# A change to a kernel

A Trainium2 kernel in raw Bass. Each change is traced through the code before it is run; then its result is given, and at the end why.

## The inputs

The reference program's inputs, by name, type and shape:

~~~text
x: float32 [4, 1024, 1024]
ctx_1024: float32 [4, 1024, 512]
L0_attn_w_qkv: float32 [1024, 3072]
L0_attn_w_out: float32 [1024, 1024]
L0_xattn_Wq: float32 [128, 512]
L0_xattn_bq: float32 [128]
L0_xattn_Wk: float32 [128, 512]
L0_xattn_bk: float32 [128]
L0_ffn_select_weight: float32 [8, 1024, 8]
L0_ffn_select_mean_diff: float32 [8, 1024]
L0_ffn_imp_center: float32 [8]
L0_ffn_imp_slope: float32 [8]
L0_ffn_lora_update: float32 [8, 1024, 8]
L0_ffn_lora_degen: float32 [8, 1024, 8]
L0_ffn_bias_w: float32 [8, 1024]
L0_ffn_debias_w: float32 [8, 1024]
~~~

## The kernel

This version passes the check below. Parts that the changes do not touch are left out, as marked.

~~~python
from contextlib import ExitStack
import concourse.bass as bass
from concourse import mybir
F32 = mybir.dt.float32
F32R = mybir.dt.float32r
BF16 = mybir.dt.bfloat16
F16 = mybir.dt.float16
I32 = mybir.dt.int32
ALU = mybir.AluOpType
ACT = mybir.ActivationFunctionType
AX_X = mybir.AxisListType.X
P = 128
BATCH, SEQ, DM = 4, 1024, 1024
HEADS, HD = 16, 64
PAIRS = HEADS // 2
TB = SEQ // P
KC = DM // P
CTX, CD = 512, 128
CC = CTX // P
CQ = SEQ // 4
EXPERTS, SEL, LOW = 8, 8, 8
FW = EXPERTS * SEL + EXPERTS * LOW + EXPERTS
GK = EXPERTS * LOW + EXPERTS
HALF = 512
EPS = 1e-5
PARTS = 4
UP_X, UP_A = 2.0 ** 10, 2.0 ** 14
NORM = 2.0 ** -24
Q_OUT = 2.0 ** -17
O_OUT = 2.0 ** -14
MASKED = -2.0 ** 110
LEAST = 2.0 ** -40
PE_BODY = """
    S2 P000+ P001+ P002+ S3 P003+ P010+ M1- S4 P011+ P012+ P013+ P100+ S5 P101+ P102+ P103+ P110+ M0 S6 WC++
    P111+ P112+ P113+ S7 P200+ P201+ P202+ P203+ P210+ P211+ P212+ S0+ S1+ P213+
"""
DVE_BODY = """
    X0 L70- L71- CL21 R0 X1 L00 L01 X2 R1 WL2+ L10 R2 X3 CL00+ L11 R3 OL1- X4 L20 L21 L30 L31 R4 CL01+
    X5 L40 L41 R5 CL10+ X6 OL0 WC++ L50 L51 R6 WL0++ CL11+ L60 L61 X7 WL1++ R7 CL20+
"""
ACT_BODY = """
# ... lines 42 to 44 left out
POOL_BODY = """
    WH2+ H00 H01 H10 H11 H20 H21 H30 H31 H40 H41 H50 H51 WH0++ H60 H61 WH1++ H70 H71
"""
SP_BODY = """
    WD2+ T0 T1 WS2+ T2 T3 T4 WD0++ T5 T6 WS0++ WS1++ WD1++ T7 V+
"""
PE_TAIL = """
# ... lines 52 to 56 left out
DVE_TAIL = """
# ... lines 58 to 66 left out
ACT_TAIL = """
# ... lines 68 to 72 left out
POOL_TAIL = """
# ... lines 74 to 78 left out
SP_TAIL = """
# ... lines 80 to 84 left out
PE_START = """
# ... lines 86 to 88 left out
DVE_START = """
# ... lines 90 to 92 left out
ACT_START = """
    AX0+ AX1+ AX2+ WN0+ AX3+ WN1+ AX4+ WN2+ AX5+ AX6+ AX7+ CH00+ CH10+ CH20+ CH01+ WN0++ WN1++ CH11+ WN2++ CH21+ WI0+++ WI1+++
"""
POOL_START = """
    AS0+ AS1+ AH0+ AS2+ AH1+ AS3+ AH2+ AS4+ AH3+ WH0+ AS5+ AH4+ WH1+ AS6+ AH5+ WH2+ AS7+ AH6+ AH7+ CF WH0++ WH1++
"""
SP_START = """
# ... lines 100 to 102 left out
ONCE = {
    ("DVE", 2, "R3"): "SM", ("PE", 2, "S5"): "SC1", ("DVE", 2, "X5"): "SC1",
}
for pair, at, row in ((0, "T0", (0, 1, 2)), (0, "T4", (3,)), (0, "T5", (4,)), (0, "T6", (5,)),
                      (1, "T1", (6,)), (1, "T2", (7,)), (1, "T3", (8,)), (1, "T5", (9,)), (1, "T6", (10,)),
                      (1, "T7", (11,))):
    ONCE["SP", pair, at] = " ".join(f"SI{e:02d}" for e in row)
for e, (pair, at) in enumerate([(n, at) for n in (0, 1) for n, at in (
        (n, "E41"), (n, "E51"), (n, "E61"), (n, "E71"), (n + 1, "E11"), (n + 1, "E21"))]):
# ... lines 112 to 125 left out
def steps(text):
    order = []
    for word in text.split():
        name = word.rstrip("+-")
        kind = name.rstrip("0123456789")
        order.append((kind, tuple(int(c) for c in name[len(kind):]), word.count("+") - word.count("-")))
    return order
def decoder_layer(nc, x, w_qkv, w_out, ctx_t, w_ctx, b_ctx, w_ffn, v_ffn, w_up, center, slope, out):
    es = ExitStack()
    with es:
        def sem(name):
            return es.enter_context(nc.semaphore(name))
        def sems(names):
            return [sem(n) for n in names.split()]
        def sb(stack, name, shape, dt=F32):
            return stack.enter_context(nc.sbuf_tensor(name, shape, dt))
        ident = sb(es, "ident", [P, P])
        ident_bf = sb(es, "ident_bf", [P, P], BF16)
        mask_bf = sb(es, "mask_bf", [P, P], BF16)
        ffn16 = sb(es, "ffn16", [P, 2, KC, FW], F16)
        up_hi = sb(es, "up_hi", [GK, DM], F32R)
        up_lo = sb(es, "up_lo", [GK, DM], F32R)
        ffn_c = sb(es, "ffn_c", [P, FW])
        center_b = sb(es, "center_b", [P, EXPERTS])
        slope_b = sb(es, "slope_b", [P, EXPERTS])
        rank = sb(es, "rank", [P, EXPERTS])
        sizes = sb(es, "sizes", [P, 104])
        squares, power, up_w, back = sizes[:, 0:36], sizes[:, 36:63], sizes[:, 63:90], sizes[:, 90:101]
        neg_half, bias_c = sizes[:, 101:102], sizes[:, 102:104]
        c_out, c_ffn, c_ffn2 = (back[:, PAIRS + i:PAIRS + i + 1] for i in range(3))
        bn1, bn2, bn3 = (sb(es, f"bn{s}", [P, 2, 2, 6]) for s in (1, 2, 3))
        mv1, mv2, mv3 = (sb(es, f"mv{s}", [P, TB, 2]) for s in (1, 2, 3))
        ve1, ve2, ve3 = (sb(es, f"ve{s}", [P, TB]) for s in (1, 2, 3))
        rs1, rs2, rs3 = (sb(es, f"rs{s}", [P, TB]) for s in (1, 2, 3))
        sh1, sh2, sh3 = (sb(es, f"sh{s}", [P, TB]) for s in (1, 2, 3))
        peak, low, den, den_s, rden = (sb(es, n, [P, 2, 2 * TB]) for n in ("peak", "low", "den", "den_s", "rden"))
        c_peak, c_low, c_den, c_den_s, c_rden = (
# ... lines 163 to 167 left out
        o16 = r2[:, :].rearrange("p (t s k q) -> p t s k q", t=TB, s=2, k=KC)
        x1 = r2[:, :].bitcast(F32).rearrange("p (t d) -> p t d", t=TB)
        pt = r3[:, :]
        at = r3[:, :].rearrange("p (s k q) -> p s k q", s=2, k=KC)
# ... lines 172 to 180 left out
        vn = sb(es, "vn", [P, 2, 2, TB, P], F16)
        xh3 = vn[:, 1, :, :, :].rearrange("p s k d -> p s (k d)")
        probs0 = sb(es, "probs0", [P, 2 * SEQ])
        cn = xh1 = probs0[:, :].bitcast(F16).rearrange("p (s h d) -> p s h d", s=2, h=2)
        probs1 = sb(es, "probs1", [P, 2 * SEQ])
        probs = [probs0, probs1]
        pn = sb(es, "pn", [P, 2, 4 * SEQ], F16)
        xn2 = pn[:, 0, 0:2 * SEQ].bitcast(F32)
        xh2 = pn[:, 0, 2 * SEQ:4 * SEQ].rearrange("p (h d) -> p h d", h=2)
        t2 = pn[:, 1, :].rearrange("p (s h k t) -> p s h k t", s=2, h=2, k=KC)
        with ExitStack() as s1:
            sel_u = sb(s1, "sel_u", [P, EXPERTS * SEL])
            sel_sq = sb(s1, "sel_sq", [P, EXPERTS * SEL])
            g8 = sb(s1, "g8", [P, 12, EXPERTS])
            g1 = sb(s1, "g1", [P, 8])
            low_h = sb(s1, "low_h", [P, 2, GK])
            lt_hi = sb(s1, "lt_hi", [GK, P], F32R)
            lt_lo = sb(s1, "lt_lo", [GK, P], F32R)
        w_raw = sb(es, "w_raw", [P, 2, KC * P])
        x_res = w_raw
        ctx_raw = w_raw[:, :, :].rearrange("p s (c d) -> p s c d", c=CC)
        with ExitStack() as s2:
            wc_raw = sb(s2, "wc_raw", [P, 2, CC, CD])
            wc_hi = sb(s2, "wc_hi", [P, 2, CC, CD], F32R)
            wc_lo = sb(s2, "wc_lo", [P, 2, CC, CD], F32R)
        w16 = sb(es, "w16", [P, 3, 2, KC, P], F16)
        with ExitStack() as s3:
            qk_hi = sb(s3, "qk_hi", [P, 2, SEQ], F32R)
            qk_lo = sb(s3, "qk_lo", [P, 2, SEQ], F32R)
        with ExitStack() as s4:
            ffn_raw = sb(s4, "ffn_raw", [P, KC, FW])
            vec_raw = sb(s4, "vec_raw", [P, KC, 2 * EXPERTS])
            ffn_prod = sb(s4, "ffn_prod", [P, KC, FW])
            up_raw = sb(s4, "up_raw", [GK, DM])
            ones = sb(s4, "ones", [P, P])
        xn3 = sb(es, "xn3", [P, 2, DM])
        t3 = sb(es, "t3", [P, 2, 2, KC, P], F16)
        wo_raw = xn3[:, 0, :]
# ... lines 219 to 221 left out
        w_pairs = nc.dram_tensor("w_pairs", (3 * PAIRS, P, 2 * KC * P), F16).ap()
        wo_pairs = nc.dram_tensor("wo_pairs", (P, 2, KC, DM), F16).ap()
        ps_s = es.enter_context(nc.psum_tensor("ps_s", [P, 2, DM], F32))
        ps_p = es.enter_context(nc.psum_tensor("ps_p", [P, 2, HALF], F32))
        ps_o = es.enter_context(nc.psum_tensor("ps_o", [P, 2, HALF], F32))
        set_in, set_cst, set_prod, set_mm, set_free, set_split, set_hi = sems(
            "set_in set_cst set_prod set_mm set_free set_split set_hi")
        scan_in = [sem(f"scan_in{s}") for s in range(3)]
        scan_ok, own_ok, own_turn, own_step, own_up, grp_part, grp_turn, grp_step, grp_ok, up_o_ok = sems(
# ... lines 231 to 246 left out
        b_bn, b_mv, b_ve, b_rs, b_sh, b_xn, b_hi, b_lo, t2_in = sems("b_bn b_mv b_ve b_rs b_sh b_xn b_hi b_lo t2_in")
        d_bn, d_mv, d_ve, d_rs, d_sh, d_xn, d_hi, d_lo, t3_in = sems("d_bn d_mv d_ve d_rs d_sh d_xn d_hi d_lo t3_in")
        k_in, kh_ok, kl_ok, jh_ok, j_ok, g_mm, qh_ok, ql_ok = sems(
            "k_in kh_ok kl_ok jh_ok j_ok g_mm qh_ok ql_ok")
# ... lines 251 to 254 left out
        out_mm, x1_ok, xm_ok, x2_ok = sems("out_mm x1_ok xm_ok x2_ok")
        f_mm, f_step, f_z, f_e, f_w, f_g, f_x, l_turn, lt_ok, ll_ok, u_mm, y_ok, y_out = sems(
            "f_mm f_step f_z f_e f_w f_g f_x l_turn lt_ok ll_ok u_mm y_ok y_out")
        bodies = {e: steps(t) for e, t in zip("PE DVE ACT POOL SP".split(),
                                              (PE_BODY, DVE_BODY, ACT_BODY, POOL_BODY, SP_BODY))}
# ... lines 260 to 263 left out
        OF_PAIR = set("WI WN WC WD WS WH WL P CH CL V S X E H L T R M OH OL".split())
        def walk(engine, attend, rest):
            for kind, args, off in starts[engine]:
                if kind in OF_PAIR:
                    attend(kind, args, off - 1)
                else:
                    rest(kind, args, 0)
            for n in range(BATCH * PAIRS):
                b, p = divmod(n, PAIRS)
                for kind, args, off in (tails if p == PAIRS - 1 else bodies)[engine]:
                    if kind in OF_PAIR:
                        m = n + off
                        if p == 0 and off == 0 and kind in ("CH", "CL"):
                            continue
                        if m // PAIRS == b or p == PAIRS - 1 and 0 <= m < BATCH * PAIRS:
                            attend(kind, args, m)
                    elif b + off < BATCH:
                        rest(kind, args, b + off)
                    if off == 0:
                        for once, which, _ in steps(ONCE.get((engine, n, kind + "".join(map(str, args))), "")):
                            rest(once, which, n // PAIRS)
        def rows(j):
            return slice(HD * j, HD * j + HD)
        def half(h):
            return slice(h * HALF, (h + 1) * HALF)
        def block_of(t):
            return slice(t * P, (t + 1) * P)
        def scores(q):
            base = HALF * (q % 2) if q < PARTS else 0
            return slice(base, base + (q + 1) * P)
        def turn_of(n, t, h):
            return 6 * n + (3 * h + t if n == 0 else 2 * t + h)
        def proj_bank(n, t, h):
            return ps_s[:, 0, half(turn_of(n, t, h) % 2)] if n % PAIRS == 0 else ps_p[:, h, :]
        def raw(n, t):
            if n == 0 or n == 1 and t == 2:
                return first_raw[:, 3 if n else t, :]
            return w_raw[:, t, :] if t < 2 else xn3[:, 1, :]
        def x_in(T):
            return x1[:, T, :] if T < TB else c_probs[:, T % 2, :]
        def junk(n):
            return pt[:, 8 * SEQ:9 * SEQ].rearrange("p (t d) -> p t d", t=TB) if n < 2 else o16[:, :, 0, PAIRS - 1, :]
        def sum_of(n, t):
            c = 8 * t + n if n < 4 or t < 2 else 32 + n - 4
            return squares[:, c:c + 1]
        def scan_sum(e):
            c = 24 + e if e < 8 else 12 + e
            return squares[:, c:c + 1]
        def scale(n, t):
            return up_w[:, 3 * n + t:3 * n + t + 1]
        def sc(n):
            return back[:, n % PAIRS:n % PAIRS + 1]
        def ctx_bank(t):
            return ps_o[:, 1, t * CQ:(t + 1) * CQ]
        def out_bank(i):
            return ps_p[:, :, :].rearrange("p h d -> p (h d)") if i < 2 else ps_s[:, i % 2, :]
        def norm3(i):
            return xn3[:, i % 3, :] if i % 3 < 2 else w_raw[:, 1, :]
        def qk_part(n, t, s, cols):
            return qk16[n % 2][:, (2 * t + s) * SEQ + cols.start:(2 * t + s) * SEQ + cols.stop]
        def pn_part(q, j, s, width):
            at0 = (2 * j + s) * width
            return pn[:, q % 2, at0:at0 + width]
        def probs_part(q, j, width):
            return probs[q % 2][:, j * SEQ:j * SEQ + width]
        def room(q):
            g, i = divmod(q, PARTS)
            return (28 * i, 28) if g else (76 + 12 * i, 12)
        def turned(q):
            at0 = room(q)[0] * P
            return pt[:, at0:at0 + 4 * (q + 1) * P].rearrange("p (a q) -> p a q", q=P)
        def keys_of(g, j, s, kb):
            q, a = max(kb, PARTS * g), 2 * j + s
            at0, step = room(q)
            return bass.AP(pt.tensor, pt.offset + (at0 + a * (q + 1) + kb) * P,
                           [pt.ap[0], [(step + a) * P, PARTS * g + PARTS - q], [1, P]])
        def heads_out(g, s, p):
            return o16[:, PARTS * g:PARTS * g + PARTS, s, p, :]
        def heads_bank(g):
            return ps_o[:, g, :].rearrange("p (t q) -> p t q", q=P)
        with nc.Block() as block:
            @block.sync
            def _(sp):
# ... lines 347 to 386 left out
                def constants():
                    sp.dma_start(ffn_raw[:, :, :], w_ffn.rearrange("(k p) c -> p k c", p=P)).then_inc(set_in, 16)
                    sp.dma_start(vec_raw[:, :, :], v_ffn.rearrange("(k p) c -> p k c", p=P)).then_inc(set_in, 16)
                    sp.dma_start(up_raw[:, :], w_up).then_inc(set_in, 16)
                    sp.dma_start(center_b[:, :], center.broadcast_to([P, EXPERTS])).then_inc(set_in, 16)
                    sp.dma_start(slope_b[:, :], slope.broadcast_to([P, EXPERTS])).then_inc(set_in, 16)
                    sp.dma_start(bias_c[:, :], b_ctx).then_inc(set_in, 16)
                def rest(kind, a, b):
# ... lines 395 to 405 left out
                    T = TB * b + i
# ... lines 407 to 440 left out
                    elif kind == "JI":
# ... lines 442 to 445 left out
                        else:
                            sp.wait_ge(y_ok, TB * b)
                        sp.dma_start(ctx_raw[:, i % 2, :, :], ctx_t[b, :, :, i * CQ:(i + 1) * CQ]).then_inc(j_in[i % 2], 16)
                    elif kind == "RI":
# ... lines 450 to 466 left out
                    elif kind == "TT":
                        sp.wait_ge(d_lo, T + 1)
                        if i >= 2:
                            sp.wait_ge(f_mm, T - 1)
                        sp.dma_start_transpose(t3[:, i % 2, :, :, :].rearrange("p s k t -> p (s k) t"),
                                               xh3.rearrange("p s d -> p (s d)")).then_inc(t3_in, 16)
                    elif kind == "YO":
                        sp.wait_ge(y_ok, T + 1)
                        sp.dma_start(out[b, i], x1[:, i, :]).then_inc(y_out, 16)
                walk("SP", attend, rest)
                sp.wait_ge(set_in, 96)
                sp.wait_ge(y_out, 16 * TB * BATCH)
            @block.tensor
            def _(pe):
                def three(ps, lhs, rhs, ks, start=True, stop=True):
                    for k in ks:
                        (lh, ll), (rh, rl) = lhs(k), rhs(k)
                        pe.matmul(ps, lh, rh, start=start and k == ks[0], stop=False)
                        pe.matmul(ps, lh, rl, start=False, stop=False)
                        mm = pe.matmul(ps, ll, rh, start=False, stop=stop and k == ks[-1])
                    return mm
                def attend(kind, a, n):
                    b, p = divmod(n, PAIRS)
                    if kind == "P":
                        t, h, part = a
                        m = turn_of(n, t, h)
                        if part == 0:
# ... lines 494 to 505 left out
                            if p == 1 and t == 0 and b > 0:
                                pe.wait_ge(y_ok, TB * b)
                        mm = three(proj_bank(n, t, h), lambda c: (w16[:, t, 0, c, :], w16[:, t, 1, c, :]),
                                   lambda c: (xt[:, 0, c, half(h)], xt[:, 1, c, half(h)]),
# ... lines 510 to 512 left out
                    elif kind == "WC":
# ... lines 514 to 516 left out
                        if n == 0:
                            pe.wait_ge(set_cst, 2)
                        else:
                            pe.wait_ge(own_up, n)
# ... lines 521 to 573 left out
                def constants():
                    pe.wait_ge(set_prod, 1)
                    pe.wait_ge(set_cst, 1)
                    for k in range(KC):
                        mm = pe.matmul(ps_p[:, 0, 0:FW], ones[:, :], ffn_prod[:, k, :], start=k == 0, stop=k == KC - 1)
                    mm.then_inc(set_mm, 1)
                def rest(kind, a, b):
                    if kind == "SC":
                        j, = a
                        pe.wait_ge(grp_part, j + 1)
                        if j == 0:
                            pe.wait_ge(set_free, 1)
                            pe.transpose(ps_p[:, 0, 0:P], part_max[:, 0:1].broadcast_to([P, P]),
                                         ident[:, :]).then_inc(grp_turn, 1)
                        else:
                            pe.wait_ge(o_ok, 4)
                            pe.wait_ge(own_up, 4)
                            for t in range(2):
                                mm = pe.transpose(ps_o[:, 1, block_of(t)], part_max[:, 1 + t:2 + t].broadcast_to([P, P]),
                                                  ident[:, :])
                            mm.then_inc(grp_turn, 1)
                        return
# ... lines 596 to 599 left out
                    T = TB * b + i
# ... lines 601 to 610 left out
                    elif kind == "N":
# ... lines 612 to 616 left out
                        for t in range(2):
                            mm = three(ps_p[:, t, :], lambda c: (qk_hi[:, 0, block_of(i)], qk_lo[:, 0, block_of(i)]),
                                       lambda c: (qk_hi[:, 1, half(t)], qk_lo[:, 1, half(t)]), [0])
                        mm.then_inc(n_mm, 1)
# ... lines 621 to 647 left out
                                pe.wait_ge(x2_ok, T - 1)
                        mm = three(ps_s[:, i % 2, half(h)], lambda c: (t2[:, i % 2, 0, c, :], t2[:, i % 2, 1, c, :]),
                                   lambda c: (at[:, 0, c, half(h)], at[:, 1, c, half(h)]), list(range(KC)))
                        if h == 1:
                            mm.then_inc(xm_ok, 1)
                    elif kind == "F":
                        pe.wait_ge(t3_in, 16 * (T + 1))
                        if T > 0:
                            pe.wait_ge(f_g, T)
                        three(ps_o[:, 0, 0:FW], lambda c: (t3[:, i % 2, 0, c, :], t3[:, i % 2, 1, c, :]),
                              lambda c: (ffn16[:, 0, c, :], ffn16[:, 1, c, :]), list(range(KC))).then_inc(f_mm, 1)
                    elif kind == "D":
                        pe.wait_ge(f_g, T + 1)
                        if T > 0:
                            pe.wait_ge(ll_ok, T)
                        pe.transpose(ps_o[0:GK, 1, 0:P], low_h[:, i % 2, :], ident[:, :]).then_inc(l_turn, 1)
                    elif kind == "U":
                        pe.wait_ge(ll_ok, T + 1)
                        if i == 0:
                            pe.wait_ge(ce_ok, TB * (b + 1))
                        else:
                            pe.wait_ge(y_ok, T)
                        for t in range(2):
                            mm = three(ps_p[:, t, :], lambda c: (lt_hi[:, :], lt_lo[:, :]),
                                       lambda c: (up_hi[:, half(t)], up_lo[:, half(t)]), [0])
                        mm.then_inc(u_mm, 1)
                walk("PE", attend, rest)
            @block.scalar
            def _(act):
                def attend(kind, a, n):
                    b, p = divmod(n, PAIRS)
                    if kind == "CH":
# ... lines 680 to 687 left out
                        else:
                            if n > 0:
                                act.wait_ge(v_in, 16 * n)
                            to = vt16[:, 0, half(h)]
                        act.activation(to, proj_bank(n, t, h), ACT.Copy, scale=Q_OUT).then_inc(ch_ok, 1)
                    elif kind == "WI":
                        t, = a
# ... lines 695 to 719 left out
                    elif kind == "OH":
# ... lines 721 to 724 left out
                        if n == 0:
                            act.wait_ge(a_lo, TB)
                        act.activation(heads_out(g, 0, p), heads_bank(g), ACT.Copy, scale=O_OUT).then_inc(oh_ok, 1)
                def rest(kind, a, b):
                    if kind == "SN":
# ... lines 730 to 737 left out
                    T = TB * b + i
# ... lines 739 to 742 left out
                    elif kind == "KH":
                        act.wait_ge(k_in, 16 * (b + 1))
                        act.activation(wc_hi[:, :, :, :], wc_raw[:, :, :, :], ACT.Copy).then_inc(kh_ok, 1)
                    elif kind == "JH":
                        act.wait_ge(j_in[i % 2], 16 * (2 * b + i // 2 + 1))
                        if i > 0:
                            act.wait_ge(g_mm, 8 * b + 2 * i)
                        else:
                            act.wait_ge(s_ok, TB * (PAIRS * (b + 1) - 1))
                        act.activation(ctx_hi[:, :, :], ctx_raw[:, i % 2, :, :], ACT.Copy).then_inc(jh_ok, 1)
                    elif kind == "QH":
                        act.wait_ge(g_mm, 8 * b + 2 * i + 2)
# ... lines 755 to 759 left out
                    elif kind == "CE":
# ... lines 761 to 763 left out
                        else:
                            act.wait_ge(n_lo, T - 1)
                        act.activation(c_probs[:, i % 2, :], ps_p[:, :, :].rearrange("p h d -> p (h d)"), ACT.Exp,
                                       bias=c_low[:, i:i + 1], scale=1.0, accum_out=c_den[:, i:i + 1]).then_inc(ce_ok, 1)
                    elif kind == "LX":
                        act.wait_ge(b_sh, T + 1)
                        if i > 0:
                            act.wait_ge(b_lo, T)
                        else:
                            for s in range(2):
                                act.wait_ge(t_in[s], 16 * 4 * PAIRS * (b + 1))
                        act.activation(xn2, x1[:, i, :], ACT.Identity, bias=sh2[:, i:i + 1],
                                       scale=rs2[:, i:i + 1]).then_inc(b_xn, 1)
                    elif kind == "TX":
                        act.wait_ge(d_sh, T + 1)
                        if i >= 3:
                            act.wait_ge(f_x, T - 2)
                        else:
                            act.wait_ge(n_mm, TB * (b + 1))
                        act.activation(norm3(i), x1[:, i, :], ACT.Identity, bias=sh3[:, i:i + 1],
                                       scale=rs3[:, i:i + 1]).then_inc(d_xn, 1)
                    elif kind == "GE":
                        act.wait_ge(f_z, T + 1)
                        act.activation(g8[:, 5, :], g8[:, 4, :], ACT.Exp, scale=-1.0).then_inc(f_e, 1)
                    elif kind == "WHI":
                        act.wait_ge(l_turn, T + 1)
                        if T > 0:
                            act.wait_ge(u_mm, T)
                        act.activation(lt_hi[:, :], ps_o[0:GK, 1, 0:P], ACT.Copy).then_inc(lt_ok, 1)
                walk("ACT", attend, rest)
            @block.vector
            def _(dve):
                def pair_rest(to, bank, scale, rounded, ok):
                    dve.scalar_tensor_tensor(out=to, in0=bank, scalar=scale, in1=rounded, op0=ALU.mult,
                                             op1=ALU.subtract).then_inc(ok, 1)
                def stats(src, bn, mv, T, ok_bn, ok_mv):
                    for h in range(2):
                        ins = dve.bn_stats(bn[:, T % 2, h, :], src[:, half(h)])
                    ins.then_inc(ok_bn, 1)
                    dve.wait_ge(ok_bn, T + 1)
                    dve.bn_aggr(mv, bn[:, T % 2, :, :].rearrange("p h c -> p (h c)")).then_inc(ok_mv, 1)
                def attend(kind, a, n):
                    b, p = divmod(n, PAIRS)
                    if kind == "WL":
# ... lines 808 to 839 left out
                    elif kind == "R":
                        q, = a
                        Q, r = TB * n + q, slice(2 * q, 2 * q + 2)
                        dve.wait_ge(e_ok, 2 * Q + 2)
                        dve.tensor_scalar(den_s[:, n % 2, r], den[:, n % 2, r], 1.0 / UP_A, None,
                                          ALU.mult).then_inc(den_ok, 1)
                        dve.wait_ge(den_ok, Q + 1)
# ... lines 847 to 857 left out
                def powers(c, greatest, step, count):
                    w = c.stop - c.start
                    def then(ins, i):
                        ins.then_inc(step, 1)
                        dve.wait_ge(step, count + i)
# ... lines 863 to 868 left out
                    else:
                        then(dve.tensor_scalar(size[:, 0:w], whole_max[:, 0:w], LEAST, None, ALU.max), 2)
                        then(dve.tensor_scalar(power[:, c].bitcast(I32), size[:, 0:w].bitcast(I32), 0x7F800000, None,
                                               ALU.bitwise_and), 3)
                    then(dve.reciprocal(inverse[:, 0:w], power[:, c]), 4)
                def own_scales(n):
                    c = 3 * n
                    dve.wait_ge(own_turn, n + 1)
                    powers(slice(c, c + 3), (ps_o[:, 1, 0:3 * P], True), own_step, 4 * n)
                    dve.tensor_scalar(up_w[:, c:c + 3], inverse[:, :], 2.0 ** 13, None, ALU.mult)
                    dve.tensor_scalar(sc(n), power[:, c:c + 1], power[:, c + 1:c + 2], 2.0 ** -15, ALU.mult,
                                      ALU.mult)
                    dve.drain().then_inc(own_up, 1)
                    dve.wait_ge(own_up, n + 1)
                def out_sizes():
                    dve.wait_ge(own_ok, 12)
                    dve.wait_ge(scan_ok, 12)
                    dve.tensor_reduce(part_max[:, 1:3], squares[:, 16:32].rearrange("p (g i) -> p g i", i=8), AX_X,
                                      ALU.max).then_inc(grp_part, 1)
                def out_scales():
                    dve.wait_ge(grp_turn, 2)
                    powers(slice(25, 27), (ps_o[:, 1, 0:2 * P], True), grp_step, 4)
                    dve.tensor_copy(up_w[:, 25:26], inverse[:, 0:1])
                    dve.tensor_scalar(up_w[:, 26:27], inverse[:, 1:2], 2.0 ** 13, None, ALU.mult)
                    dve.tensor_scalar(c_out, power[:, 25:26], power[:, 26:27], 2.0 ** -19, ALU.mult, ALU.mult)
                    dve.drain().then_inc(grp_ok, 1)
                    dve.wait_ge(grp_ok, 2)
                def ffn_scale():
                    c = slice(24, 25)
                    dve.wait_ge(grp_turn, 1)
                    powers(c, (ps_p[:, 0, 0:P], False), grp_step, 0)
                    dve.tensor_scalar(up_w[:, c], inverse[:, 0:1], 2.0 ** 13, None, ALU.mult)
                    dve.tensor_scalar(c_ffn, power[:, c], 2.0 ** -23, None, ALU.mult)
                    dve.tensor_scalar(c_ffn2, power[:, c], -2.0 ** -22, None, ALU.mult)
                    dve.drain().then_inc(grp_ok, 1)
                    dve.wait_ge(grp_ok, 1)
                def constants():
                    dve.wait_ge(set_in, 96)
                    for lo_c, hi_c, src in ((0, 64, 0), (64, 128, EXPERTS)):
                        dve.tensor_tensor(
                            ffn_prod[:, :, lo_c:hi_c].rearrange("p k (n s) -> p k n s", s=SEL),
                            ffn_raw[:, :, lo_c:hi_c].rearrange("p k (n s) -> p k n s", s=SEL),
                            vec_raw[:, :, src:src + EXPERTS].unsqueeze(3).broadcast_to([P, KC, EXPERTS, SEL]), ALU.mult)
                    dve.tensor_tensor(ffn_prod[:, :, 128:FW], ffn_raw[:, :, 128:FW], vec_raw[:, :, 0:EXPERTS],
                                      ALU.mult).then_inc(set_prod, 1)
                    dve.tensor_reduce(part_max[:, 0:1], ffn_raw[:, :, :].rearrange("p k c -> p (k c)"), AX_X, ALU.max,
                                      apply_absolute_value=True).then_inc(grp_part, 1)
                    dve.tensor_copy(up_hi[:, :], up_raw[:, :]).then_inc(set_split, 1)
                    dve.wait_ge(set_split, 1)
                    dve.tensor_tensor(up_lo[:, :], up_raw[:, :], up_hi[:, :].bitcast(F32), ALU.subtract)
                    dve.wait_ge(set_mm, 1)
                    dve.tensor_copy(ffn_c[:, :], ps_p[:, 0, 0:FW]).then_inc(set_free, 1)
                def ffn_rest():
                    dve.wait_ge(set_hi, 1)
                    dve.scalar_tensor_tensor(out=ffn16[:, 1, :, :], in0=ffn_raw[:, :, :], scalar=up_w[:, 24:25],
                                             in1=ffn16[:, 0, :, :], op0=ALU.mult, op1=ALU.subtract)
                STEPS = 13
                def gate_step(ins, T, count):
                    ins.then_inc(f_step, 1)
                    dve.wait_ge(f_step, T * STEPS + count)
                def gate_scores(T, i):
                    ps = ps_o[:, 0, 0:FW]
                    dve.wait_ge(f_mm, T + 1)
                    gate_step(dve.scalar_tensor_tensor(out=sel_u[:, :], in0=ps[:, 0:64], scalar=c_ffn, in1=ffn_c[:, 0:64],
                                                       op0=ALU.mult, op1=ALU.subtract), T, 1)
                    dve.tensor_tensor(sel_sq[:, :], sel_u[:, :], sel_u[:, :], ALU.mult)
                    gate_step(dve.tensor_scalar(g1[:, 0:1], mv3[:, i, 1:2], float(DM) / UP_X ** 2, rs3[:, i:i + 1], ALU.mult,
                                                ALU.mult), T, 2)
                    gate_step(dve.tensor_scalar(g1[:, 1:2], g1[:, 0:1], rs3[:, i:i + 1], None, ALU.mult), T, 3)
                    dve.tensor_reduce(g8[:, 0, :], sel_sq[:, :].rearrange("p (n s) -> p n s", s=SEL), AX_X, ALU.add)
                    gate_step(dve.scalar_tensor_tensor(out=g8[:, 1, :], in0=ps[:, 128:FW], scalar=c_ffn2,
                                                       in1=ffn_c[:, 128:FW], op0=ALU.mult, op1=ALU.add), T, 4)
                    gate_step(dve.tensor_scalar(g8[:, 2, :], g8[:, 1, :], g1[:, 1:2], None, ALU.add), T, 5)
                    gate_step(dve.reciprocal(g8[:, 1, :], g8[:, 2, :]), T, 6)
                    gate_step(dve.tensor_tensor(g8[:, 3, :], g8[:, 0, :], g8[:, 1, :], ALU.mult), T, 7)
                    gate_step(dve.tensor_tensor(g8[:, 2, :], g8[:, 3, :], center_b[:, :], ALU.subtract), T, 8)
                    dve.tensor_tensor(g8[:, 4, :], g8[:, 2, :], slope_b[:, :], ALU.mult).then_inc(f_z, 1)
                    dve.scalar_tensor_tensor(out=low_h[:, i % 2, 0:64], in0=ps[:, 64:128], scalar=c_ffn, in1=ffn_c[:, 64:128],
                                             op0=ALU.mult, op1=ALU.subtract)
                def gate_choice(T, i):
                    dve.wait_ge(f_e, T + 1)
                    gate_step(dve.tensor_scalar(g8[:, 6, :], g8[:, 5, :], 1.0, None, ALU.add), T, 9)
                    gate_step(dve.reciprocal(g8[:, 7, :], g8[:, 6, :]), T, 10)
                    gate_step(dve.tensor_reduce(g1[:, 2:3], g8[:, 7, :], AX_X, ALU.max), T, 11)
                    dve.tensor_scalar(g1[:, 4:5], g1[:, 2:3], -1.0 / UP_X, 1.0 / UP_X, ALU.mult, ALU.add)
                    gate_step(dve.scalar_tensor_tensor(out=g8[:, 8, :], in0=g8[:, 7, :], scalar=g1[:, 2:3], in1=rank[:, :],
                                                       op0=ALU.is_equal, op1=ALU.mult), T, 12)
                    gate_step(dve.tensor_reduce(g1[:, 3:4], g8[:, 8, :], AX_X, ALU.max), T, 13)
                    dve.tensor_scalar(low_h[:, i % 2, 64:GK], g8[:, 8, :], g1[:, 3:4], g1[:, 2:3], ALU.is_equal,
                                      ALU.mult).then_inc(f_w, 1)
                    dve.wait_ge(f_w, T + 1)
                    lh = low_h[:, i % 2, 0:64].rearrange("p (n h) -> p n h", h=LOW)
                    dve.tensor_tensor(lh, lh, low_h[:, i % 2, 64:GK].unsqueeze(2).broadcast_to([P, EXPERTS, LOW]),
                                      ALU.mult).then_inc(f_g, 1)
                    dve.scalar_tensor_tensor(out=x1[:, i, :], in0=norm3(i), scalar=g1[:, 4:5], in1=x1[:, i, :],
                                             op0=ALU.mult, op1=ALU.add).then_inc(f_x, 1)
                def rest(kind, a, b):
                    i, = a if a else (0,)
                    T = TB * b + i
                    if kind == "SM":
                        out_sizes()
                    elif kind == "SC":
                        if i == 0:
                            ffn_scale()
                        else:
                            out_scales()
                    elif kind == "CS":
                        constants()
                    elif kind == "CF":
                        ffn_rest()
                    elif kind == "VF":
# ... lines 980 to 988 left out
                    elif kind == "AL":
                        dve.wait_ge(a_hi, T + 1)
                        dve.tensor_tensor(xh1[:, T % 2, 1, :], x_in(T), xh1[:, T % 2, 0, :],
                                          ALU.subtract).then_inc(a_lo, 1)
                    elif kind == "VL":
                        dve.wait_ge(woh_ok, i + 1)
                        pair_rest(wo16[:, i % 2, 1, :], wo_raw, up_o[:, i:i + 1], wo16[:, i % 2, 0, :], wo_ok)
                    elif kind == "KL":
                        dve.wait_ge(kh_ok, b + 1)
                        dve.tensor_tensor(wc_lo[:, :, :, :], wc_raw[:, :, :, :], wc_hi[:, :, :, :].bitcast(F32),
                                          ALU.subtract).then_inc(kl_ok, 1)
                    elif kind == "JL":
                        dve.wait_ge(jh_ok, 4 * b + i + 1)
                        dve.tensor_tensor(ctx_lo[:, :, :], ctx_raw[:, i % 2, :, :], ctx_hi[:, :, :].bitcast(F32),
                                          ALU.subtract).then_inc(j_ok, 1)
                    elif kind == "QL":
                        if b == 0 and i == 0:
# ... lines 1006 to 1008 left out
                        for t in range(2):
                            r = slice(i * CQ, (i + 1) * CQ)
                            dve.scalar_tensor_tensor(out=qk_lo[:, t, r], in0=ctx_bank(t), scalar=bias_c[:, t:t + 1],
                                                     in1=qk_hi[:, t, r].bitcast(F32), op0=ALU.add,
                                                     op1=ALU.subtract).then_inc(ql_ok, 1)
                    elif kind == "CX":
                        c = slice(i, i + 1)
                        dve.wait_ge(n_mm, T + 1)
                        dve.tensor_reduce(c_peak[:, c], ps_p[:, :, :].rearrange("p h d -> p (h d)"), AX_X,
                                          ALU.max).then_inc(n_peak, 1)
                        dve.wait_ge(n_peak, T + 1)
                        dve.tensor_scalar(c_low[:, c], c_peak[:, c], -1.0, None, ALU.mult).then_inc(n_low, 1)
                    elif kind == "CR":
                        c = slice(i, i + 1)
                        dve.wait_ge(ce_ok, T + 1)
                        dve.tensor_scalar(c_den_s[:, c], c_den[:, c], 1.0 / UP_A, None, ALU.mult).then_inc(n_den, 1)
                        dve.wait_ge(n_den, T + 1)
                        dve.reciprocal(c_rden[:, c], c_den_s[:, c]).then_inc(n_r, 1)
# ... lines 1027 to 1029 left out
                    elif kind == "RA":
                        dve.wait_ge(out_mm, T + 1)
                        dve.wait_ge(xr_in[i % 2], 16 * (T // 2 + 1))
                        dve.scalar_tensor_tensor(out=x1[:, i, :], in0=out_bank(i), scalar=c_out, in1=x_res[:, i % 2, :],
                                                 op0=ALU.mult, op1=ALU.add).then_inc(x1_ok, 1)
                    elif kind == "LB":
                        dve.wait_ge(x1_ok, T + 1)
                        stats(x1[:, i, :], bn2, mv2[:, i, :], T, b_bn, b_mv)
                    elif kind == "LL":
                        dve.wait_ge(b_hi, T + 1)
                        dve.tensor_tensor(xh2[:, 1, :], xn2, xh2[:, 0, :], ALU.subtract).then_inc(b_lo, 1)
                    elif kind == "XB":
                        dve.wait_ge(xm_ok, T + 1)
                        dve.scalar_tensor_tensor(out=x1[:, i, :], in0=ps_s[:, i % 2, :], scalar=1.0 / (UP_X * UP_A),
                                                 in1=x1[:, i, :], op0=ALU.mult, op1=ALU.add).then_inc(x2_ok, 1)
                    elif kind == "TB":
                        dve.wait_ge(x2_ok, T + 1)
                        stats(x1[:, i, :], bn3, mv3[:, i, :], T, d_bn, d_mv)
                    elif kind == "TL":
                        dve.wait_ge(d_hi, T + 1)
                        dve.tensor_tensor(xh3[:, 1, :], norm3(i), xh3[:, 0, :], ALU.subtract).then_inc(d_lo, 1)
                    elif kind == "GA":
                        gate_scores(T, i)
                    elif kind == "GB":
                        gate_choice(T, i)
                    elif kind == "WLO":
                        dve.wait_ge(lt_ok, T + 1)
                        dve.tensor_tensor(lt_lo[:, :], ps_o[0:GK, 1, 0:P], lt_hi[:, :].bitcast(F32),
                                          ALU.subtract).then_inc(ll_ok, 1)
                    elif kind == "Y":
                        dve.wait_ge(u_mm, T + 1)
                        dve.wait_ge(f_x, T + 1)
                        dve.tensor_tensor(x1[:, i, :], ps_p[:, :, :].rearrange("p h d -> p (h d)"), x1[:, i, :],
                                          ALU.add).then_inc(y_ok, 1)
                walk("DVE", attend, rest)
            @block.gpsimd
            def _(pool):
                def rounded(to, src, scale, ok):
                    pool.tensor_scalar(to, src, scale, 1.0, ALU.mult, ALU.mult).then_inc(ok, 1)
                def sigma(T, mv, ve, rs, sh, ok_mv, ok_ve, ok_rs, ok_sh):
                    pool.wait_ge(ok_mv, T + 1)
                    pool.tensor_scalar(ve, mv[:, 1:2], EPS, UP_X ** -2, ALU.add, ALU.mult).then_inc(ok_ve, 1)
                    pool.wait_ge(ok_ve, T + 1)
                    pool.tensor_tensor(rs, ve, neg_half[:, :], ALU.pow).then_inc(ok_rs, 1)
                    pool.wait_ge(ok_rs, T + 1)
                    pool.tensor_scalar(sh, mv[:, 0:1], rs, -1.0, ALU.mult, ALU.mult).then_inc(ok_sh, 1)
                def attend(kind, a, n):
                    b, p = divmod(n, PAIRS)
                    if kind == "WH":
# ... lines 1079 to 1096 left out
                def rest(kind, a, b):
                    if kind == "CF":
                        pool.wait_ge(grp_ok, 1)
                        pool.tensor_scalar(ffn16[:, 0, :, :], ffn_raw[:, :, :], up_w[:, 24:25], 1.0, ALU.mult,
                                           ALU.mult).then_inc(set_hi, 1)
                        return
                    i, = a
                    T = TB * b + i
                    if kind == "AS":
                        sigma(T, mv1[:, i, :], ve1[:, i:i + 1], rs1[:, i:i + 1], sh1[:, i:i + 1], a_mv, a_ve, a_rs, a_sh)
                    elif kind == "AH":
                        pool.wait_ge(a_xn, T + 1)
                        if T >= 2:
                            pool.wait_ge(xt_in[T % 2], 16 * (T // 2))
                        if i < 2 and b > 0:
                            for s in range(2):
                                pool.wait_ge(at_in[s], 16 * 4 * b)
                        rounded(xh1[:, T % 2, 0, :], x_in(T), 1.0, a_hi)
                    elif kind == "VH":
                        pool.wait_ge(wo_in, 16 * (i + 1))
                        pool.wait_ge(up_o_ok, i // 2 + 1)
                        if i >= 2:
                            pool.wait_ge(wo_st[i % 2], 16 * (i // 2))
                        rounded(wo16[:, i % 2, 0, :], wo_raw, up_o[:, i:i + 1], woh_ok)
                    elif kind == "CHI":
                        pool.wait_ge(n_r, T + 1)
                        if i < 2:
                            pool.wait_ge(l_ok, 2 * TB * PAIRS * (b + 1))
                        else:
                            pool.wait_ge(at_in[i % 2], 16 * (T // 2))
                        rounded(cn[:, i % 2, 0, :], c_probs[:, i % 2, :], c_rden[:, i:i + 1], n_hi)
                    elif kind == "LS":
                        sigma(T, mv2[:, i, :], ve2[:, i:i + 1], rs2[:, i:i + 1], sh2[:, i:i + 1], b_mv, b_ve, b_rs, b_sh)
                    elif kind == "LH":
                        pool.wait_ge(b_xn, T + 1)
                        if T > 0:
                            pool.wait_ge(t2_in, 16 * T)
                        rounded(xh2[:, 0, :], xn2, 1.0, b_hi)
                    elif kind == "TS":
                        sigma(T, mv3[:, i, :], ve3[:, i:i + 1], rs3[:, i:i + 1], sh3[:, i:i + 1], d_mv, d_ve, d_rs, d_sh)
                    elif kind == "TH":
                        pool.wait_ge(d_xn, T + 1)
                        if T > 0:
                            pool.wait_ge(t3_in, 16 * T)
                        rounded(xh3[:, 0, :], norm3(i), 1.0, d_hi)
                pool.memset(ones[:, :], 1.0)
                pool.memset(neg_half[:, :], -0.5)
                for n in range(EXPERTS):
                    pool.memset(rank[:, n:n + 1], float(EXPERTS - n))
                pool.memset(ident[:, :], 0.0)
                pool.memset(ident_bf[:, :], 0.0)
                pool.memset(mask_bf[:, :], 0.0)
                pool.drain().then_inc(set_cst, 1)
                pool.wait_ge(set_cst, 1)
                for m in (ident, ident_bf):
                    pool.affine_select(out=m[:, :], in_=m[:, :], compare_op=ALU.not_equal, fill=1.0,
                                       base=0, pattern=[[-1, P]], channel_multiplier=1)
                pool.affine_select(out=mask_bf[:, :], in_=mask_bf[:, :], compare_op=ALU.is_ge, fill=MASKED,
                                   base=0, pattern=[[-1, P]], channel_multiplier=1)
                pool.drain().then_inc(set_cst, 1)
                walk("POOL", attend, rest)
def kernel(x, ctx_1024, L0_attn_w_qkv, L0_attn_w_out, L0_xattn_Wq, L0_xattn_bq, L0_xattn_Wk, L0_xattn_bk,
           L0_ffn_select_weight, L0_ffn_select_mean_diff, L0_ffn_imp_center, L0_ffn_imp_slope,
           L0_ffn_lora_update, L0_ffn_lora_degen, L0_ffn_bias_w, L0_ffn_debias_w):
    import numpy as np
    import concourse.bacc as bacc
    from concourse.bass_utils import run_bass_kernel_spmd
    def by_columns(w, n):
        return np.asarray(w).transpose(1, 0, 2).reshape(DM, n)
    w = np.asarray(L0_attn_w_qkv).reshape(2, CC, P, 3, PAIRS, P).transpose(4, 3, 2, 0, 1, 5)
    arrays = {
        "x": np.asarray(x).reshape(BATCH, TB, P, DM),
        "w_qkv": w.reshape(3 * PAIRS, P, 2, CC, P),
        "w_out": np.asarray(L0_attn_w_out).reshape(KC, P, DM),
        "ctx_t": np.asarray(ctx_1024).transpose(0, 2, 1).reshape(BATCH, CC, P, SEQ).transpose(0, 2, 1, 3),
        "w_ctx": np.stack([np.asarray(m).T.reshape(CC, P, CD) for m in (L0_xattn_Wq, L0_xattn_Wk)]).transpose(2, 0, 1, 3),
# ... lines 1173 to 1175 left out
        "v_ffn": np.concatenate([np.asarray(L0_ffn_select_mean_diff).T, np.asarray(L0_ffn_debias_w).T], axis=1),
        "w_up": np.concatenate([np.asarray(L0_ffn_lora_degen).transpose(0, 2, 1).reshape(EXPERTS * LOW, DM),
                                np.asarray(L0_ffn_bias_w)], axis=0),
        "center": np.asarray(L0_ffn_imp_center).reshape(1, EXPERTS),
        "slope": np.asarray(L0_ffn_imp_slope).reshape(1, EXPERTS),
    }
    arrays = {n: np.ascontiguousarray(a) for n, a in arrays.items()}
    nc = bacc.Bacc("TRN2", target_bir_lowering=False, num_devices=1)
    args = [nc.dram_tensor(f"in_{n}", a.shape, mybir.dt.from_np(a.dtype), kind="ExternalInput").ap()
            for n, a in arrays.items()]
    out = nc.dram_tensor("out", (BATCH, TB, P, DM), F32, kind="ExternalOutput").ap()
    decoder_layer(nc, *args, out)
    result = run_bass_kernel_spmd(nc, [{f"in_{n}": a for n, a in arrays.items()}], core_ids=[0])
    return result.results[0]["out"].reshape(BATCH, SEQ, DM)
~~~

## The check

Each version is built for the chip and then run in the instruction-level simulator with its race detector on. The run must end, and the outputs must be finite and agree with the reference within bounds. A version can fail by a data race, a semaphore race, a deadlock, NaN or inf, wrong values, a read of memory that it has not written, or a refusal by the build. The simulator fills memory that was never written with NaN and refuses most reads of bytes that still belong to an earlier tile. The race detector takes semaphore waits and drains, with what follows from them, as order. Queue order serves between TensorE's matmuls and transposes, except in the row-tile case below; on another engine it does not order a compute instruction's write after an earlier compute instruction's read, whatever the distance. It also counts as data races, when nothing orders them, two engines on one PSUM bank and 32-partition quadrant, reads included; two matmuls from different row tiles of one tiling mode into one bank and quadrant; and two Pool instructions in which different Q7 cores both read or both write the same 16 partitions, the cores being counted from each operand's start partition. A wait on an engine's compute instruction covers its earlier compute instructions. Most reads of SBUF or PSUM bytes last written under another tensor's name are refused, padding included.

## Change 1, to the kernel above

~~~diff
--- before.py
+++ after.py
@@ -21,6 +21,7 @@
 EXPERTS, SEL, LOW = 8, 8, 8
 FW = EXPERTS * SEL + EXPERTS * LOW + EXPERTS
 GK = EXPERTS * LOW + EXPERTS
+GR = GK + 1
 HALF = 512
 EPS = 1e-5
 PARTS = 4
@@ -143,8 +144,8 @@
         ident_bf = sb(es, "ident_bf", [P, P], BF16)
         mask_bf = sb(es, "mask_bf", [P, P], BF16)
         ffn16 = sb(es, "ffn16", [P, 2, KC, FW], F16)
-        up_hi = sb(es, "up_hi", [GK, DM], F32R)
-        up_lo = sb(es, "up_lo", [GK, DM], F32R)
+        up_hi = sb(es, "up_hi", [GR, DM], F32R)
+        up_lo = sb(es, "up_lo", [GR, DM], F32R)
         ffn_c = sb(es, "ffn_c", [P, FW])
         center_b = sb(es, "center_b", [P, EXPERTS])
         slope_b = sb(es, "slope_b", [P, EXPERTS])
@@ -193,9 +194,9 @@
             sel_sq = sb(s1, "sel_sq", [P, EXPERTS * SEL])
             g8 = sb(s1, "g8", [P, 12, EXPERTS])
             g1 = sb(s1, "g1", [P, 8])
-            low_h = sb(s1, "low_h", [P, 2, GK])
-            lt_hi = sb(s1, "lt_hi", [GK, P], F32R)
-            lt_lo = sb(s1, "lt_lo", [GK, P], F32R)
+            low_h = sb(s1, "low_h", [P, 2, GR])
+            lt_hi = sb(s1, "lt_hi", [GR, P], F32R)
+            lt_lo = sb(s1, "lt_lo", [GR, P], F32R)
         w_raw = sb(es, "w_raw", [P, 2, KC * P])
         x_res = w_raw
         ctx_raw = w_raw[:, :, :].rearrange("p s (c d) -> p s c d", c=CC)
@@ -660,7 +661,7 @@
                         pe.wait_ge(f_g, T + 1)
                         if T > 0:
                             pe.wait_ge(ll_ok, T)
-                        pe.transpose(ps_o[0:GK, 1, 0:P], low_h[:, i % 2, :], ident[:, :]).then_inc(l_turn, 1)
+                        pe.transpose(ps_o[0:GR, 1, 0:P], low_h[:, i % 2, :], ident[:, :]).then_inc(l_turn, 1)
                     elif kind == "U":
                         pe.wait_ge(ll_ok, T + 1)
                         if i == 0:
@@ -777,7 +778,7 @@
                     elif kind == "TX":
                         act.wait_ge(d_sh, T + 1)
                         if i >= 3:
-                            act.wait_ge(f_x, T - 2)
+                            act.wait_ge(d_lo, T - 2)
                         else:
                             act.wait_ge(n_mm, TB * (b + 1))
                         act.activation(norm3(i), x1[:, i, :], ACT.Identity, bias=sh3[:, i:i + 1],
@@ -789,7 +790,7 @@
                         act.wait_ge(l_turn, T + 1)
                         if T > 0:
                             act.wait_ge(u_mm, T)
-                        act.activation(lt_hi[:, :], ps_o[0:GK, 1, 0:P], ACT.Copy).then_inc(lt_ok, 1)
+                        act.activation(lt_hi[:, :], ps_o[0:GR, 1, 0:P], ACT.Copy).then_inc(lt_ok, 1)
                 walk("ACT", attend, rest)
             @block.vector
             def _(dve):
@@ -913,9 +914,12 @@
                                       ALU.mult).then_inc(set_prod, 1)
                     dve.tensor_reduce(part_max[:, 0:1], ffn_raw[:, :, :].rearrange("p k c -> p (k c)"), AX_X, ALU.max,
                                       apply_absolute_value=True).then_inc(grp_part, 1)
-                    dve.tensor_copy(up_hi[:, :], up_raw[:, :]).then_inc(set_split, 1)
+                    dve.memset(up_hi[EXPERTS * LOW:GR, :].bitcast(F32), 1.0)
+                    dve.memset(up_lo[EXPERTS * LOW:GR, :].bitcast(F32), 0.0).then_inc(set_split, 1)
                     dve.wait_ge(set_split, 1)
-                    dve.tensor_tensor(up_lo[:, :], up_raw[:, :], up_hi[:, :].bitcast(F32), ALU.subtract)
+                    dve.tensor_copy(up_hi[0:GK, :], up_raw[:, :]).then_inc(set_split, 1)
+                    dve.wait_ge(set_split, 2)
+                    dve.tensor_tensor(up_lo[0:GK, :], up_raw[:, :], up_hi[0:GK, :].bitcast(F32), ALU.subtract)
                     dve.wait_ge(set_mm, 1)
                     dve.tensor_copy(ffn_c[:, :], ps_p[:, 0, 0:FW]).then_inc(set_free, 1)
                 def ffn_rest():
@@ -956,12 +960,13 @@
                     gate_step(dve.tensor_reduce(g1[:, 3:4], g8[:, 8, :], AX_X, ALU.max), T, 13)
                     dve.tensor_scalar(low_h[:, i % 2, 64:GK], g8[:, 8, :], g1[:, 3:4], g1[:, 2:3], ALU.is_equal,
                                       ALU.mult).then_inc(f_w, 1)
+                    dve.tensor_scalar(low_h[:, i % 2, GK:GR], sh3[:, i:i + 1], g1[:, 4:5], None, ALU.mult)
+                    dve.tensor_scalar(ve3[:, i:i + 1], rs3[:, i:i + 1], g1[:, 4:5], 1.0, ALU.mult,
+                                      ALU.add).then_inc(f_x, 1)
                     dve.wait_ge(f_w, T + 1)
                     lh = low_h[:, i % 2, 0:64].rearrange("p (n h) -> p n h", h=LOW)
                     dve.tensor_tensor(lh, lh, low_h[:, i % 2, 64:GK].unsqueeze(2).broadcast_to([P, EXPERTS, LOW]),
                                       ALU.mult).then_inc(f_g, 1)
-                    dve.scalar_tensor_tensor(out=x1[:, i, :], in0=norm3(i), scalar=g1[:, 4:5], in1=x1[:, i, :],
-                                             op0=ALU.mult, op1=ALU.add).then_inc(f_x, 1)
                 def rest(kind, a, b):
                     i, = a if a else (0,)
                     T = TB * b + i
@@ -1054,13 +1059,14 @@
                         gate_choice(T, i)
                     elif kind == "WLO":
                         dve.wait_ge(lt_ok, T + 1)
-                        dve.tensor_tensor(lt_lo[:, :], ps_o[0:GK, 1, 0:P], lt_hi[:, :].bitcast(F32),
+                        dve.tensor_tensor(lt_lo[:, :], ps_o[0:GR, 1, 0:P], lt_hi[:, :].bitcast(F32),
                                           ALU.subtract).then_inc(ll_ok, 1)
                     elif kind == "Y":
                         dve.wait_ge(u_mm, T + 1)
                         dve.wait_ge(f_x, T + 1)
-                        dve.tensor_tensor(x1[:, i, :], ps_p[:, :, :].rearrange("p h d -> p (h d)"), x1[:, i, :],
-                                          ALU.add).then_inc(y_ok, 1)
+                        dve.scalar_tensor_tensor(out=x1[:, i, :], in0=x1[:, i, :], scalar=ve3[:, i:i + 1],
+                                                 in1=ps_p[:, :, :].rearrange("p h d -> p (h d)"), op0=ALU.mult,
+                                                 op1=ALU.add).then_inc(y_ok, 1)
                 walk("DVE", attend, rest)
             @block.gpsimd
             def _(pool):
~~~

### Trace

1. The diff, in order.
- `GR = GK + 1` = 73.
- `up_hi`, `up_lo` go from 72 to 73 partitions, with the same bytes per partition.
- `low_h` goes to `[P, 2, 73]`; `lt_hi`, `lt_lo` gain one partition.
- D: the transpose writes `ps_o[0:73, 1, 0:128]`.
- TX: for i >= 3 the wait becomes `d_lo >= T - 2` instead of `f_x >= T - 2`.
- WHI reads 73 rows.
- `constants` on DVE: two memsets of rows 64..72, a second count on `set_split`, and the copy and subtract limited to `0:GK`.
- `gate_choice`: two small writes (`low_h` column 72, `ve3[:, i]`). The second carries `f_x`. The full-width update of `x1` is gone.
- WLO takes 73 rows. Y becomes `x1 * ve3 + ps_p`.

2. Is the arithmetic the same? Before, `norm3 * g + x1` was added to the product, with `norm3 = x1 * rs3 + sh3` and `g = g1[:, 4:5]`. That equals `x1 * (1 + rs3 * g) + sh3 * g + product`. `ve3` now holds `rs3 * g + 1.0`. Column 72 holds `sh3 * g`, and row 72 of `up_hi` is 1.0. The factor UP_X in `rs3` and `sh3` is cancelled by the `1 / UP_X` in `g`, as before. In U, `three` gives `lt_hi*up_hi + lt_hi*up_lo + lt_lo*up_hi`. For row 72 that is hi*1 + hi*0 + lo*1, the whole value. The product had no further scale in the old Y, so none is missing. Values agree.

3. Who writes rows 64..72 of `up_hi` and `up_lo`? The memsets cover all nine, starting at partition 64. The first memset has no increment, but the second raises `set_split` to 1, and `dve.wait_ge(set_split, 1)` covers both. The copy then overwrites rows 0..71 of `up_hi` and raises the count to 2. The wait for 2 precedes the subtract, which reads `up_hi[0:GK]` and writes `up_lo[0:GK]`. Row 72 keeps 1.0 and 0.0. All shapes are 72 x 1024. No other printed line waits on `set_split`.

4. Can the PE read these rows too early? The U of T = 0 waits for `ll_ok >= 1`, raised by a DVE instruction far behind `constants`, and a wait covers that engine's earlier instructions. The memsets write through `.bitcast(F32)` into tensors read as F32R. The name and the element size are the same, and 1.0 and 0.0 survive any rounding. The Trainium skill does not say whether a build checks the dtype of such a producer. This stays a small build risk.

5. Is `low_h` complete before D? For T = 0, slot 0: columns 0..63 come from `gate_scores`, 64..71 from the `f_w` instruction, and 72 from the new `tensor_scalar`. All three precede the `f_g` instruction on DVE, and D waits `f_g >= T + 1`. At T = 2 slot 0 is reused. The transpose of T = 0 must have finished: WHI waited `l_turn >= 1`, `lt_ok` followed, and WLO on DVE waits `lt_ok >= 1`. Column 72 is written later in the gate than columns 0..63, so it needs no order beyond what those already have. Its position in the tail depends on the left-out `DVE_TAIL`, which the change does not alter.

6. Operands of the two small writes. `g1[:, 4:5]` is written between gate steps 11 and 12. The waits for 12 and 13 cover it. `sh3` and `rs3` come from Pool's `sigma`. ACT waited `d_sh >= T + 1` before TX, then came `d_xn`, `d_hi`, `d_lo`, `t3_in`, `f_mm`, and DVE waits `f_mm >= T + 1`. Both reads are ordered. At T + 1 the rewrite of `g1[:, 4:5]` comes after the `f_step` waits of that tile, which cover the previous tile's readers.

7. `ve3` now has two writers. Pool writes it in `sigma`, then reads it for the power; `ok_rs` is counted and waited for before `sh`, so `d_sh` implies the read is over. The DVE write at `f_x` lies behind the same chain as step 6. For the next batch, T = 8 with i = 0: Pool first waits `d_mv >= 9`. That comes from a DVE `bn_aggr` queued behind batch 0's Y, and the wait covers that earlier reader of `ve3[:, 0]`. The same wait covers DVE's reads of `rs3` and `sh3`. No race here.

8. The TX wait. `norm3(i)` has three slots. At i = 3, T = 3 the slot `xn3[:, 0, :]` last held tile 0. Its readers are now Pool's TH (`d_hi`) and DVE's TL. `d_lo >= 1` means TL of tile 0 has finished, and TL itself waited for `d_hi >= 1`, so the Pool read is over. The third reader, the old update, is removed. At i = 7 the slot held tile 4, and `d_lo >= 5` is exactly its TL. In batch 1, T = 11 needs `d_lo >= 9`, tile 8's TL. For i < 3 the `n_mm` wait is as before, with one reader fewer in the previous batch.

9. Does the earlier TX create a cycle? `d_lo` of a tile is a prerequisite of its `f_mm`, and hence of its old `f_x`. The new wait is met whenever the old one was, so no new deadlock arises.

10. Does Y have its inputs? `x1[:, i, :]` was last written by XB, and TB waited `x2_ok >= T + 1`. ACT's TX read of it precedes `d_xn`, behind the chain to `f_mm`. `dve.wait_ge(f_x, T + 1)` covers `ve3`, and `u_mm >= T + 1` covers the two banks of `ps_p`. Only `in1` is in PSUM, so the rule of one PSUM tensor input in the Trainium skill (PSUM page) is kept. The scalar is `[P, 1]` fp32 in SBUF. The in-place output names the same elements as `in0`, at the same positions.

11. PSUM extent. The transpose output of 73 rows touches quadrants 0, 1 and 2, the same three as 72 rows. WHI waits for `l_turn`, WLO for `lt_ok`, and the next D for `ll_ok >= T`, so no two engines share `ps_o` bank 1 in a new way. In U, K = 73 still fits the array.

12. Memory. `low_h` grows by 8 bytes per partition. The group under `s1` is 256 + 256 + 384 + 32 + 584 + 512 + 512 = 2536 bytes, plus a little padding. `w_raw` follows on the same room. Its second half, used by `norm3`, starts 4096 bytes in, beyond the group. The larger `low_h` reaches nothing new there.

13. Other users of `f_x`: the printed ones are TX (now gone) and Y. Left-out parts of `attend` could hold more. `f_x` now fires before the `f_g` instruction, so it no longer implies that one, but no printed wait depends on this.

14. Weighing. No fault was found. The riskiest access is TX overwriting a `norm3` slot, closed by `act.wait_ge(d_lo, T - 2)` with the full-width reader removed; next is the reuse of `ve3`, closed by Pool's wait on `d_mv`. What remains is the F32 memset into F32R tensors at the build, and unseen waits on `f_x`. The forecast is that it passes.

Verdict before the run: it passes the check (chance of passing: 82 in 100).

### Result

The version passed the check. It also gave the right result on a Trainium2 chip.

## Why change 1 passed

A near version failed with a data race:

~~~text
RaceCondition: Serialization hazard (Pool instruction with Q7 core 4 writing SBUF partitions 64-79 then Pool instruction with Q7 core 0 writing SBUF partitions 64-79): the earlier instruction is Pool instruction #14 and engine Pool is only synchronized with Pool instructions through #4 when the current instruction issues; two Q7 cores both reading, or both writing, the same 16 SBUF partitions at the same time can corrupt data and hang the Pool engine (seen on trn2 hardware). Make the Pool engine wait for the earlier instruction's completion before it issues the current one.
Earlier instruction:
[cut]
~~~

From that version to this one:

~~~diff
--- before.py
+++ after.py
@@ -915,7 +915,9 @@
                     dve.tensor_reduce(part_max[:, 0:1], ffn_raw[:, :, :].rearrange("p k c -> p (k c)"), AX_X, ALU.max,
                                       apply_absolute_value=True).then_inc(grp_part, 1)
-                    dve.wait_ge(set_cst, 1)
+                    dve.memset(up_hi[EXPERTS * LOW:GR, :].bitcast(F32), 1.0)
+                    dve.memset(up_lo[EXPERTS * LOW:GR, :].bitcast(F32), 0.0).then_inc(set_split, 1)
+                    dve.wait_ge(set_split, 1)
                     dve.tensor_copy(up_hi[0:GK, :], up_raw[:, :]).then_inc(set_split, 1)
-                    dve.wait_ge(set_split, 1)
+                    dve.wait_ge(set_split, 2)
                     dve.tensor_tensor(up_lo[0:GK, :], up_raw[:, :], up_hi[0:GK, :].bitcast(F32), ALU.subtract)
                     dve.wait_ge(set_mm, 1)
@@ -1148,6 +1150,4 @@
                 for n in range(EXPERTS):
                     pool.memset(rank[:, n:n + 1], float(EXPERTS - n))
-                pool.memset(up_hi[EXPERTS * LOW:GR, :].bitcast(F32), 1.0)
-                pool.memset(up_lo[EXPERTS * LOW:GR, :].bitcast(F32), 0.0)
                 pool.memset(ident[:, :], 0.0)
                 pool.memset(ident_bf[:, :], 0.0)
~~~

The easiest place to break was the filling of the new row 72 of `up_hi` and `up_lo`. The slice `EXPERTS * LOW:GR` starts at partition 64.

In the near version Pool did this, straight after the memsets of `rank`, which start at partition 0. By the rule in the message and the settled counting of cores from the operand's start partition, a start-0 memset has core 4 on partitions 64-79, while a start-64 memset has core 0 there. The message reports exactly that order, core 4 then core 0, with Pool synchronised only through #4. The pair is likely a `rank` memset (#14) and the memset of `up_hi`. The drain before `set_cst` comes only later.

Here both fills are DVE memsets, and the printed Pool memsets and `affine_select` calls all start at partition 0, so each core keeps its own partitions among them.

On DVE the fill overlaps the copy in rows 64 to 71. `dve.wait_ge(set_split, 1)` orders copy after fill, and `dve.wait_ge(set_split, 2)` orders the subtract after the copy. U's wait on `ll_ok` lies behind DVE work after these.

The other risk, TX overwriting a `norm3` slot earlier than before, is held by `act.wait_ge(d_lo, T - 2)`: TL has read the slot, TL waited for Pool's `d_hi`, and the old `x1` update that read `norm3(i)` is gone.

The trace in hindsight. The forecast was right. Step 3 decided the new rows: nine rows filled, then copy and subtract behind counts 1 and 2. Step 8 decided the reused slot; recounted, tiles 3, 7 and 11 wait for `d_lo` 1, 5 and 9, the TL of tiles 0, 4 and 8. The byte sum of 2536 also holds.

The trace noted "starting at partition 64" but did not ask what that start would mean on Pool, the danger the near version met.

The result settles step 4's doubt about F32 memsets into F32R tensors at the build, and step 13's about unseen waits on `f_x`, as far as the check goes. Steps 5, 7 and 13 rested partly on left-out lines, steps 5 and 7 on the order in `DVE_TAIL`.

To carry over. When a change adds an initialisation of a slice that starts at a nonzero partition, check which engine does it: on Pool, map the Q7 cores from that start and look for neighbouring Pool instructions with another start and no completion wait or drain between. On DVE, check that overlapping fill, copy and read are each separated by a counted wait or an explicit drain.
